# A change to a kernel

A Trainium2 kernel in raw Bass. Each change is traced through the code before it is run; then its result is given, and at the end why.

## The inputs

From the reference program:

~~~python
kernel_name = 'mk_adaln_d2_jaxref_r4_3f2461'
~~~

The reference program's inputs, by name, type and shape:

~~~text
L0_attn_query: float32 [8, 512, 256]
L0_attn_W_Q: float32 [16, 256, 1]
L0_attn_W_K: float32 [16, 256, 1]
L0_attn_W_V: float32 [16, 256, 64]
L0_attn_W_O: float32 [256, 64, 16]
L0_ffn_router_w: float32 [256, 4]
L0_ffn_router_b: float32 [4]
L0_ffn_w1: float32 [4, 256, 1024]
L0_ffn_w3: float32 [4, 256, 1024]
L0_ffn_w2: float32 [4, 1024, 256]
L0_c: float32 [8, 256]
L0_wmod: float32 [256, 1536]
L1_attn_w_qkvw: float32 [256, 1024]
L1_attn_w_out: float32 [256, 256]
L1_ffn_Wr: float32 [256, 8]
L1_ffn_br: float32 [8]
L1_ffn_W1: float32 [8, 256, 1024]
L1_ffn_W2: float32 [8, 1024, 256]
L1_c: float32 [8, 256]
L1_wmod: float32 [256, 1536]
~~~

## The kernel

This version passes the check below. Parts that the changes do not touch are left out, as marked.

~~~python
import math
import concourse.bass as bass
from concourse import mybir
fp32 = mybir.dt.float32
i32 = mybir.dt.int32
f16 = mybir.dt.float16
ALU = mybir.AluOpType
ACT = mybir.ActivationFunctionType
AX = mybir.AxisListType
B, S, D = 8, 512, 256
T = B * S
NT = T // 128
PI = math.pi
BIGW = 39680
# ... lines 15 to 21 stand in the diff
n_xn n_xa n_xT n_v n_hi n_lo pj_ps qk rl_ps qt seld nmr pm pm_d s_ps sm mx_ps e_ps e_sb vm vm_p vr rcp fin
# ... lines 23 to 26 left out
    def wait_ge(self, sem, n):
        if self.passed.get(sem, 0) < n:
            self.passed[sem] = n
            self.e.wait_ge(sem, n)
class Serial:
    def __init__(self, lane, sem, n):
        self.lane, self.sem, self.n = lane, sem, n
    def next(self):
        if self.n:
            self.lane.wait_ge(self.sem, self.n)
        self.n += 1
        return self.sem
# ... lines 39 to 43 left out
def shaped(v, shape):
    if len(shape) == 1:
        return v
    names = "abcdef"[:len(shape)]
    return v.rearrange(f"p ({' '.join(names)}) -> p {' '.join(names)}", **dict(zip(names[1:], shape[1:])))
def program(nc, x_in, wqk_in, wv_in, wo_in, rw_in, rb_in, w1_in, w3_in, w2_in, c0_in, m0_in,
# ... lines 50 to 52 left out
    with ctx:
        def sb(name, shape, dt=fp32):
            return ctx.enter_context(nc.sbuf_tensor(name, shape, dt))
        def dram(name, shape, dt=fp32):
            return nc.dram_tensor(name, shape, dt, kind="Internal").ap()
# ... lines 58 to 68 stand in the diff
        ident = sb("ident", [128, 128])
        ident16 = sb("ident16", [128, 128], f16)
        neg16 = sb("neg16", [128, 128], f16)
        tri = sb("tri", [128, 128], f16)
# ... lines 73 to 80 stand in the diff
        half_pi = sb("half_pi", [128, 1])
        bnst = sb("bnst", [128, 4, 6])
        pcol = sb("pcol", [128, 1])
        ps = [ctx.enter_context(nc.psum_tensor(f"ps{i}", [128, 512], fp32)) for i in range(8)]
        def view(off, *shape, dt=None, parts=128):
            n = math.prod(shape)
            words = n // 2 if dt == f16 else n
            assert off + words <= BIGW, (off, shape)
            v = BIG[0:parts, off:off + words]
            return shaped(v.bitcast(dt) if dt is not None else v, shape)
        class Area:
# ... lines 92 to 100 left out
            def pair(self, *shape):
# ... lines 102 to 104 left out
        def bank(i, *shape):
            return shaped(ps[i][:, 0:math.prod(shape)], shape)
        def bank16(i):
            return shaped(ps[i][:, 0:256].bitcast(f16), (4, 128))
        def bank_pair(i):
            return ps[i][:, :].bitcast(f16).rearrange("p (k t) -> p k t", k=4)
        def steps(n, depth, t):
            return [(k, t - k) for k in reversed(range(depth)) if 0 <= t - k < n]
        area = Area(22912)
# ... lines 114 to 129 stand in the diff
        assert lap <= 22912, lap
# ... lines 131 to 150 stand in the diff
        for i in range(NT):
# ... lines 152 to 156 left out
        class Moe:
            def __init__(self, l, E, CH, w_rt, b_rt, gated):
# ... lines 159 to 166 left out
                NS = self.NS
# ... lines 168 to 223 left out
        CV = [len(m.slabs) for m in M]
# ... lines 225 to 245 left out
        for l in range(2):
            NS = M[l].NS
            slot_base[l] = dict(
                hi=[0, 0, 0, 0] if l == 0 else [16 * len(range(k, M[0].NS, 4)) for k in range(4)],
# ... lines 250 to 254 left out
        area = Area(0)
        HF = [area.pair(2, 2048)]
        KQ = area(16, 128)
# ... lines 258 to 271 left out
        OF = area(16, 64)
        assert area.at <= 32768
        area = Area(33792)
        OI, OIT = area.ring(2, D), area.ring(2, 2, 2, 128, dt=f16)
        assert area.at <= 35584
        area = Area(35584)
        HF.append(area.pair(2, 2048))
        area = Area(36992)
# ... lines 280 to 307 left out
        NQ = 64
# ... lines 309 to 314 stand in the diff
            return (n % 2, n % 2) if n < N_IN else (2 + n % 4, 2 + n % 2)
# ... lines 316 to 327 left out
        LATE_RS = ((slice(0, 20), 24, 49, 51), (slice(24, 28), 24, 50, 52), (slice(20, 24), 28, 53, 54), (slice(28, 32), 32, 55, 56))
# ... lines 329 to 341 left out
        ov = out.rearrange("(t p) d -> p t d", p=128)
# ... lines 343 to 361 stand in the diff
                    sp.wait_ge(s["cv_lo"], at(l, "cv_lo") + c - 1)
                if c >= CV[l]:
# ... lines 364 to 370 left out
                x, n, src, k, hf = M[l].slabs[c]
                e.dma_start(shaped(st[c % 2], (k // 2, 2048 // k)),
                            src[:, hf * k // 2:(hf + 1) * k // 2, :]).then_inc(ld_cv[c % 2], 16)
            def convert_store(l, c):
# ... lines 375 to 385 left out
                x, n, src, k, hf = M[l].slabs[c]
# ... lines 387 to 389 left out
            def convert(l, c):
                if c == 0:
                    convert_load(l, 0)
# ... lines 393 to 401 stand in the diff
                    sp.wait_ge(st_cv[k], slot_base[l]["sv"] + 32 * (CV[l] // 2))
                e.dma_start(BIG16[:, i * n:(i + 1) * n], WD[l][:, i * n:(i + 1) * n]).then_inc(ld_ew, 16)
# ... lines 404 to 452 left out
            def heads_out(c):
                bh, ci = c // 4, c % 4
                for part, cut in enumerate(finish_cuts(c)):
                    sp.wait_ge(s["fin"], 2 * c + 2 * part + 2)
# ... lines 457 to 465 stand in the diff
                    sp.wait_ge(s["o_ps"], n - 3)
                k = out_slot(n)[0]
                e.dma_start(OI[k], OWv[out_tile(n)]).then_inc(ld_oi[k], 16)
# ... lines 469 to 528 left out
        def tensor(e):
            pe = Lane(e)
            def mm(o, lhsT, rhs, start, stop):
                return e.matmul(o, lhsT, rhs, start=start, stop=stop, skip_group_check=True)
            pe.wait_ge(s["konst"], 2)
            pe.wait_ge(s["silu"], 1)
            for l in range(2):
                for k in range(2):
                    last = e.transpose(pT[:, l, k, :], CS[:, l, k * 128:(k + 1) * 128], ident[0:8, 0:8])
# ... lines 538 to 544 stand in the diff
                    for k in range(2):
                        m = mm(pc[:, blk, :], WM[:, l, k, 128 * blk:128 * blk + 128], cT[:, l, k, :], k == 0, k == 1)
# ... lines 547 to 574 stand in the diff
                        pe.wait_ge(s["lo"], n + 1)
                        for kk in range(2):
                            for p, (a, w) in enumerate(HALVES):
                                m = mm(qkp[n // 16][:, n % 16, :], (hTh, hTl)[a][:, kk, n * 128:(n + 1) * 128], Wqk[w][:, kk, :],
                                       kk == 0 and p == 0, kk == 1 and p == 2)
                        m.then_inc(s["qk_ps"], 1)
                    if k == 2:
# ... lines 582 to 589 left out
                        m.then_inc(s["xT_ps"], 1)
            def vr_free(u):
# ... lines 592 to 598 stand in the diff
                    pe.wait_ge(s["kvf"], 4 * i + 2 * hf + 2)
                else:
                    pe.wait_ge(s["yg"], 2 * i + 1)
            def values(i):
                for hf in range(2):
# ... lines 604 to 606 left out
                    pe.wait_ge(s["lo"], i + 1)
                    for k in range(2):
                        for p, (a, w) in enumerate(HALVES):
                            m = mm(ps[4 + vr_no[u] % 2][:, :], (hTh, hTl)[a][:, k, i * 128:(i + 1) * 128],
# ... lines 611 to 628 stand in the diff
                    pe.wait_ge(s["hd"], i + 1)
                    if i:
                        pe.wait_ge(s["ht_lo"], 2 * (i - 1) + q + 1)
# ... lines 632 to 637 stand in the diff
            def heads_out(i):
                u = ("p", i, 0)
                vr_free(u)
                pe.wait_ge(s["w_lo"], 3)
                for j in range(8):
                    pe.wait_ge(s["ht_lo"], 2 * i + j // 4 + 1)
                    for p, (a, w) in enumerate(HALVES):
                        m = mm(ps[4 + vr_no[u] % 2][:, 0:256], HT[i % 2][a][:, j, :], Wo[w][:, j, :],
                               j == 0 and p == 0, j == 7 and p == 2)
                m.then_inc(s["pr_ps"], 1)
# ... lines 648 to 653 stand in the diff
                kv = KVP[i % 3]
                for j in range(2):
                    for hf in range(2):
                        for m2 in range(2):
# ... lines 658 to 663 left out
                if i % 4 != 3:
                    pe.wait_ge(s["rd"], 4 * i + 4)
                    for j in range(2):
                        for hf in range(2):
# ... lines 668 to 673 stand in the diff
            heads_out(NT - 1)
# ... lines 675 to 695 left out
            def scale_rows(l, g):
# ... lines 697 to 705 stand in the diff
                    m = gate(1, 0, ps[1 + p % 3][:, 256 * (b % 2):], b)
# ... lines 707 to 782 left out
            def second_experts():
                l, m_ = 1, M[1]
                NS = m_.NS
# ... lines 786 to 847 left out
            def gate_back(g):
                if g >= 3:
                    pe.wait_ge(s["cb_m"], at(1, "cb_m") + 4 * (g - 3) + 4)
                else:
                    pe.wait_ge(s["y"], at(1, "y") + M[1].NS)
# ... lines 853 to 858 stand in the diff
                if t in GATE_TICKS:
                    gate_pair(GATE_TICKS.index(t))
# ... lines 861 to 898 left out
            def turn_qk(c, bs):
                src = KQ.rearrange("p h (s f d) -> p d s f h", s=2, d=4)
# ... lines 901 to 1004 left out
        def vector(e):
            dve = Lane(e)
            def tt(o, a, b, op):
                return e.tensor_tensor(o, a, b, op)
            def moments(n, i):
                r = n % 4
                if n >= 4:
                    dve.wait_ge(s["bn"], 2 * (n - 4) + 2)
                e.bn_stats(bnst[:, r, :], X[:, i, :]).then_inc(s["bn"], 1)
                dve.wait_ge(s["bn"], 2 * n + 1)
                e.bn_aggr(stat[:, i, :], bnst[:, r, :]).then_inc(s["bn"], 1)
            def stats(n, i, var=None, dev=None):
                if var is None:
                    var, dev = stat[:, i - 3:i + 1, 1], rstd[:, i - 3:i + 1]
                moments(n, i)
                if n % 4 == 3:
                    g = n // 4
                    dve.wait_ge(s["bn"], 2 * n + 2)
                    e.tensor_scalar(dev, var, 1e-5, None, ALU.add).then_inc(s["rs_v"], 1)
                    dve.wait_ge(s["rs_a"], g + 1)
                    e.reciprocal(dev, dev).then_inc(s["rs_v"], 1)
            def xnorm(dst, i):
# ... lines 1027 to 1079 stand in the diff
                        dve.wait_ge(s["xT_ps"], n + 1)
                        dve.wait_ge(s["modc"], 2)
                        if n >= 5:
                            dve.wait_ge(s["lo"], n - 4)
                        for kk in range(2):
                            e.tensor_scalar(vr0[n % 5][:, kk, :], ps[6 + n % 2][:, kk * 128:(kk + 1) * 128], modT[:, 0, 2 + kk, b:b + 1],
                                            modT[:, 0, kk, b:b + 1], ALU.mult, ALU.add).then_inc(s["v_d"], 1)
                    if k == 0:
                        dve.wait_ge(s["rs_v"], 2 * (n // 4) + 2)
# ... lines 1089 to 1099 stand in the diff
                    for j, q in ((0, QC), (1, QS)):
# ... lines 1101 to 1126 stand in the diff
                    tt(HT[i % 2][1][:, 4 * q:4 * q + 4, :], ps[6 + q][:, :].rearrange("p (j n) -> p j n", j=4),
# ... lines 1128 to 1134 stand in the diff
                dve.wait_ge(s["yg"], 2 * i + 1)
                tt(X[:, i, :], X[:, i, :], YG0[i % 2], ALU.add).then_inc(s["yg"], 1)
                dve.wait_ge(s["yg"], 2 * i + 2)
# ... lines 1138 to 1144 stand in the diff
                for j, q in ((0, QC), (1, QS)):
                    for hf in range(2):
                        tt(heads_of(tm[:, j, hf * 512:hf * 512 + 512]), heads_of(ps[2 * j + hf][:, :]),
                           bc(q[:, i, 8 * hf:8 * hf + 8], 2, 64), ALU.mult).then_inc(s["rd"], 1)
                if i:
                    heads_lo(i - 1)
                if i + 2 < NT:
# ... lines 1152 to 1157 stand in the diff
            attended(NT - 1)
# ... lines 1159 to 1185 left out
            def routing(l):
                m_ = M[l]
                E, CH, NS = m_.E, m_.CH, m_.NS
# ... lines 1189 to 1442 left out
            def deviation(g):
                cut = LATE_RS[g][0]
                dve.wait_ge(s["bn"], 2 * (3 * NT + LATE_RS[g][1]))
                e.tensor_scalar(rstd[:, cut], stat[:, cut, 1], 1e-5, None, ALU.add).then_inc(s["rs_v"], 1)
            def factor(g):
                cut = LATE_RS[g][0]
# ... lines 1449 to 1488 left out
        def scalar(e):
            act = Lane(e)
            def copy(o, i):
                return e.activation(o, i, ACT.Copy)
            def root(g, dev):
                act.wait_ge(s["rs_v"], 2 * g + 1)
                e.activation(dev, dev, ACT.Sqrt).then_inc(s["rs_a"], 1)
            def row(i):
# ... lines 1497 to 1513 stand in the diff
                            act.wait_ge(s["v_d"], 2 * (n // 2) + 2)
                        else:
                            act.wait_ge(s["v_a"], 2 * (n // 2) + 2)
                        copy(hTh[:, :, n * 128:(n + 1) * 128], vr0[n % 5]).then_inc(s["hi"], 1)
                    if k == 3 and n % 2 == 0:
                        b = n // 4
                        act.wait_ge(s["xT_ps"], n + 1)
                        act.wait_ge(s["modc"], 2)
                        if n >= 5:
                            act.wait_ge(s["lo"], n - 4)
# ... lines 1524 to 1542 stand in the diff
                        cut = slice(hf * 512, hf * 512 + 512)
# ... lines 1544 to 1550 left out
                        copy(KVP[i % 3][0][:, j, cut], KVF[i % 2][:, j, cut]).then_inc(s["kv_hi"], 1)
            def heads_hi(i):
                for q in range(2):
# ... lines 1554 to 1561 stand in the diff
                    act.wait_ge(s["wug"], c - C_OUT + 1)
                else:
                    act.wait_ge(ld_cv[c % 2], slot_base[l]["cv"] + 16 * (c // 2 + 1))
                if c >= 2:
                    act.wait_ge(st_cv[c % 2], slot_base[l]["sv"] + 32 * (c // 2))
                st, pr = (M[0].st, M[0].hv) if l else (cv_st, cv_pr)
# ... lines 1568 to 1573 stand in the diff
                    heads_hi(i - 1)
                if i + 2 < NT:
# ... lines 1576 to 1583 stand in the diff
                act.wait_ge(ld_r, slot_base[l]["r"] + 32)
                copy(M[l].RW[0].rearrange(FLAT), M[l].RWf.rearrange(FLAT)).then_inc(s["rw_hi"], 1)
# ... lines 1586 to 1655 left out
            def second_experts():
                l, m_ = 1, M[1]
                NS = m_.NS
# ... lines 1659 to 1705 left out
            def merge_tick(t):
# ... lines 1707 to 1714 left out
                if 0 <= n < NT:
# ... lines 1716 to 1720 left out
                    for kk in range(2):
                        e.activation(vr1[n % 4][:, kk, :], ps[6 + n % 2][:, kk * 128:(kk + 1) * 128], ACT.Identity,
                                     bias=modT[:, 1, kk, b:b + 1], scale=modT[:, 1, 2 + kk, b:b + 1]).then_inc(s["n_v"], 1)
# ... lines 1724 to 1800 left out
            def late_root(g):
                act.wait_ge(s["rs_v"], LATE_RS[g][2])
                cut = rstd[:, LATE_RS[g][0]]
# ... lines 1804 to 1828 left out
        def gpsimd(e):
# ... lines 1830 to 1835 left out
            def tt(o, a, b, op):
                return e.tensor_tensor(o, a, b, op)
# ... lines 1838 to 1847 left out
            affine(tri[:, :], ALU.is_ge, 0.0, 0, [[1, 128]], -1).then_inc(k, 1)
            affine(stri[:, :], ALU.is_ge, 0.0, -1, [[1, 128]], -1).then_inc(k, 1)
            affine(atri[:, :], ALU.is_ge, 0.0, -1, [[-1, 128]], 1).then_inc(k, 1)
            affine(sel[:, :, :], ALU.not_equal, 1.0, 0, [[-1, 8], [0, 128]], 1).then_inc(k, 1)
# ... lines 1852 to 1858 stand in the diff
                        cut = slice(n * 128, (n + 1) * 128)
                        tt(hTl[:, :, cut], vr0[n % 5], hTh[:, :, cut], ALU.subtract).then_inc(s["lo"], 1)
            def spread_lo(i):
                for hf in range(2):
                    for j in range(2):
                        cut = slice(hf * 512, hf * 512 + 512)
# ... lines 1865 to 1867 left out
            def convert(l, c):
                pool.wait_ge(s["cv_hi"], at(l, "cv_hi") + c + 1)
                st, pr = (M[0].st, M[0].hv) if l else (cv_st, cv_pr)
                w = cv_width(l, c)
                tt(pr[c % 2][1][:, 0:w], st[c % 2][:, 0:w], pr[c % 2][0][:, 0:w], ALU.subtract).then_inc(s["cv_lo"], 1)
            spread_lo(0)
            spread_lo(1)
# ... lines 1875 to 1882 stand in the diff
# ... lines 1883 to 1894 left out
            def routing(l):
                m_ = M[l]
                NS = m_.NS
# ... lines 1898 to 1994 left out
            def values(q):
# ... lines 1996 to 2000 left out
                tt(PV[q % 2][:, 1, n:16, 0:4, :], bc(PV[q % 2][:, 1, n:16, 4, :], 2, 4), v[:, n:16], ALU.mult).then_inc(s["vm_p"], 1)
            def divide(c, part=0):
                cut = finish_cuts(c)[part]
# ... lines 2004 to 2010 stand in the diff
                pool.wait_ge(s["fin"], 2 * c + 2 * part + 1)
                tt(OF[:, cut], OF[:, cut], WT[c % 3][:, cut], ALU.mult).then_inc(s["fin"], 1)
# ... lines 2013 to 2068 left out
~~~

## The check

Each version is built for the chip and then run in the instruction-level simulator with its race detector on. The run must end, and the outputs must be finite and agree with the reference within bounds. A version can fail by a data race, a semaphore race, a deadlock, NaN or inf, wrong values, a read of memory that it has not written, or a refusal by the build. The simulator fills memory that was never written with NaN and refuses most reads of bytes that still belong to an earlier tile. The race detector takes semaphore waits and drains, with what follows from them, as order. Queue order serves between TensorE's matmuls and transposes, except in the row-tile case below; on another engine it does not order a compute instruction's write after an earlier compute instruction's read, whatever the distance. It also counts as data races, when nothing orders them, two engines on one PSUM bank and 32-partition quadrant, reads included; two matmuls from different row tiles of one tiling mode into one bank and quadrant; and two Pool instructions in which different Q7 cores both read or both write the same 16 partitions, the cores being counted from each operand's start partition. A wait on an engine's compute instruction covers its earlier compute instructions. Most reads of SBUF or PSUM bytes last written under another tensor's name are refused, padding included.

## Change 1, to the kernel above

~~~diff
--- before.py
+++ after.py
@@ -15,7 +15,7 @@
 HALVES = ((0, 0), (0, 1), (1, 0))
 FLAT = "p a b -> p (a b)"
 KONST = 15
-SIGNALS = """konst silu cT_ps cT modc_ps modc modr_ps modr modg gr_ps gr bn rs_v rs_a xn xT_ps v_a v_d hi lo qk_ps
+SIGNALS = """konst silu cT_ps cT modc_ps modc modr_ps modr modg mh_hi mh_lo gr_ps gr bn rs_v rs_a xn xT_ps v_a v_d hi lo qk_ps
 w_hi w_lo th ck_hi ck_lo kc_ps dn V_ps kvf kv_hi kv_lo cum cum_b rd hd hdT_ps ht_hi ht_lo pr_ps yg cv_hi cv_lo
 sc_ps hr hs_hi hs_hp hs_lo hT_ps hT lg_ps rw_hi rw_lo rt rt_a rt_p rt_ps it a1_a mp_ps
 tn_ps hTc up_ps su um uT_ps ut_hi ut_lo dn_ps y g_ps cb_a cb_s cb_m cb_x cb_y
@@ -58,11 +58,11 @@
         s = {n: ctx.enter_context(nc.semaphore(n)) for n in SIGNALS}
         def slots(name, n):
             return [ctx.enter_context(nc.semaphore(f"{name}{i}")) for i in range(n)]
-        ld_c, ld_w, ld_r, ld_aw, ld_ew, st_o = slots("ld_c", 1)[0], slots("ld_w", 1)[0], slots("ld_r", 1)[0], slots("ld_aw", 1)[0], slots("ld_ew", 1)[0], slots("st_o", 1)[0]
-        ld_x, ld_m = slots("ld_x", 4), slots("ld_m", 2)
+        ld_c, ld_w, ld_r, ld_aw, ld_ew, st_o = slots("ld_c", 1)[0], slots("ld_w", 2), slots("ld_r", 1)[0], slots("ld_aw", 1)[0], slots("ld_ew", 1)[0], slots("st_o", 1)[0]
+        ld_x, ld_m = slots("ld_x", 5), slots("ld_m", 3)
         ld_cv, st_cv = slots("ld_cv", 2), slots("st_cv", 2)
         st_hb, ld_hi, st_y, ld_yi = slots("st_hb", 4), slots("ld_hi", 4), slots("st_y", 2), slots("ld_yi", 3)
-        st_ow, ld_oi, ld_wu = slots("st_ow", 8), slots("ld_oi", 6), slots("ld_wu", 2)
+        st_ow, ld_oi, ld_wu = slots("st_ow", 2), slots("ld_oi", 6), slots("ld_wu", 2)
         X = sb("X", [128, NT, D])
         BIG = sb("BIG", [128, BIGW])
         BIG16 = BIG[:, :].bitcast(f16)
@@ -73,8 +73,8 @@
         atri = sb("atri", [128, 128], f16)
         stri = sb("stri", [128, 128], f16)
         ones = sb("ones", [128, 128], f16)
-        sel = sb("sel", [8, 8, 128])
-        MOD = sb("MOD", [8, 2, 6 * D])
+        sel = sb("sel", [8, 8, 128], f16)
+        MH = sb("MH", [8, 2, 2, 4 * D], f16)
         modT = sb("modT", [128, 2, 4, 8])
         stat = sb("stat", [128, NT, 2])
         rstd = sb("rstd", [128, NT])
@@ -114,16 +114,16 @@
         WM = area(2, 2, 6 * D)
         CS = area(2, D, parts=8)
         cT = area(2, 2, 8)
-        GT = area(2, 2, D, parts=8)
         wst = area(4160)
         xn0, vr0 = area.ring(6, D), area.ring(5, 2, 128)
         area = Area(0)
         hTh, hTl = area.pair(2, T)
         QC, QS, TH = area(NT, 32), area(NT, 32), area(NT, 32)
-        DN = TH[:, 0:16, :].rearrange("p a b -> p (a b)").rearrange("p (t n) -> p t n", n=16)
-        D2 = TH[:, 16:32, :].rearrange("p a b -> p (a b)").rearrange("p (t n) -> p t n", n=16)
         Wqk, Wv, Wo = area.pair(2, 32), area.pair(2, 1024), area.pair(8, D)
+        cv_at = area.at
         cv_st, cv_pr = area.ring(2, 1024), area.pairs(2, 1024)
+        MF0, GT = view(cv_at, 4 * D, parts=8), view(cv_at + 1024, 2, D, parts=8)
+        cks = view(cv_at + 2048, 2, 2, NT, 16, dt=f16)
         YG0 = area.ring(2, D)
         GB = area(8, D)
         lap = area.at
@@ -131,20 +131,22 @@
         area = Area(lap)
         KVF = area.ring(2, 2, 1024)
         KVP = area.pairs(3, 2, 1024)
-        cks = view(area.at, 2, 2, NT, 16, dt=f16)
         TM = area.ring(2, 2, 1024)
         HT = area.pairs(2, 8, 128)
-        gview = MOD.rearrange("b l (u v d) -> b l u v d", u=2, v=3)[:, :, :, 2, :]
-        cview = MOD.rearrange("b l (u v d) -> b l u v d", u=2, v=3)[:, :, :, 1, :]
+        MF = [MF0, area(4 * D, parts=8)]
         pT, pc = bank(0, 2, 2, 8), bank(4, 4, 8)
-        qkp = [bank(i, 16, 32) for i in (0, 5)]
-        cumb = [bank(2 + j, 8, 4, 16) for j in range(2)]
-        cumc, cums = bank(2, NT, 16), bank(3, NT, 16)
+        qkp = [bank(i, 16, 32) for i in (0, 3)]
+        cumb = [bank(i, 2, 4, 4, 16) for i in (0, 7)]
         weights0 = ((Wqk, 0, 64), (Wv, 64, 2112), (Wo, 2112, 4160))
-        ROWS = {3: (0, 0), 6: (0, 1), 8: (0, 2), 13: (1, 0), 15: (1, 1), 17: (1, 2)}
+        ROWS = {14: (0, 0), 16: (0, 1), 20: (1, 0), 22: (1, 1)}
         row_no = {lj: i for i, lj in enumerate(ROWS.values())}
+        T_COLUMNS, T_GATES, T_HALVES, T_GB = 18, 18, 26, (28, 29, 30, 31)
         A_TICKS = NT + 8
+        T_TANH, T_KEYS, T_SUMS, T_DIVIDE = 25, 27, 29, 31
+        AHEAD, C_FIRST = 5, 7
         GATE_TICKS = (6, 12, 18, 24)
+        def x_slot(i):
+            return i // 4 if i < 8 else 1 + i // 8
         def heads_of(ap):
             return ap.rearrange("p (h e) -> p h e", e=64)
         VR = [("v", 0, 0), ("v", 0, 1), ("v", 1, 0), ("v", 1, 1)]
@@ -309,6 +311,8 @@
         N_IN, N_LATE = 24, 28
         def finish_cuts(c):
             return (slice(0, 12), slice(12, 16)) if c == 7 else (slice(0, 16),)
+        def stored(c):
+            return 64 * (c // 2) + 64 * len(finish_cuts(c))
         def out_tile(n):
             return 4 * batch_of(n // 4) + n % 4
         def out_slot(n):
@@ -343,19 +347,22 @@
         def sync(e):
             sp = Lane(e)
             xv = x_in.rearrange("(t p) d -> p t d", p=128)
-            def load_x(i):
-                e.dma_start(X[:, 8 * i:8 * i + 8, :], xv[:, 8 * i:8 * i + 8, :]).then_inc(ld_x[i], 16)
+            def load_x(k, a, b):
+                e.dma_start(X[:, a:b, :], xv[:, a:b, :]).then_inc(ld_x[k], 16)
+            m0, m1 = (m.rearrange("(k p) n -> p k n", p=128) for m in (m0_in, m1_in))
             e.dma_start(CS[:, 0, :], c0_in).then_inc(ld_c, 16)
             e.dma_start(CS[:, 1, :], c1_in).then_inc(ld_c, 16)
-            load_x(0)
-            e.dma_start(WM[:, 0], m0_in.rearrange("(k p) n -> p k n", p=128)).then_inc(ld_m[0], 16)
-            load_x(1)
-            e.dma_start(shaped(wst[:, 0:64], (2, 32)), wqk_in.rearrange("(k p) n -> p k n", p=128)).then_inc(ld_w, 16)
-            e.dma_start(shaped(wst[:, 64:2112], (2, 1024)), wv_in.rearrange("(k p) n -> p k n", p=128)).then_inc(ld_w, 16)
-            e.dma_start(shaped(wst[:, 2112:4160], (8, 256)), wo_in.rearrange("(k p) n -> p k n", p=128)).then_inc(ld_w, 16)
-            load_x(2)
-            load_x(3)
-            e.dma_start(WM[:, 1], m1_in.rearrange("(k p) n -> p k n", p=128)).then_inc(ld_m[1], 16)
+            load_x(0, 0, 4)
+            e.dma_start(WM[:, 0, :, 0:512], m0[:, :, 0:512]).then_inc(ld_m[0], 16)
+            load_x(1, 4, 8)
+            load_x(2, 8, 16)
+            e.dma_start(shaped(wst[:, 0:64], (2, 32)), wqk_in.rearrange("(k p) n -> p k n", p=128)).then_inc(ld_w[0], 16)
+            load_x(3, 16, 24)
+            e.dma_start(WM[:, 0, :, 512:1536], m0[:, :, 512:1536]).then_inc(ld_m[1], 16)
+            load_x(4, 24, 32)
+            e.dma_start(shaped(wst[:, 64:2112], (2, 1024)), wv_in.rearrange("(k p) n -> p k n", p=128)).then_inc(ld_w[1], 16)
+            e.dma_start(WM[:, 1], m1).then_inc(ld_m[2], 16)
+            e.dma_start(shaped(wst[:, 2112:4160], (8, 256)), wo_in.rearrange("(k p) n -> p k n", p=128)).then_inc(ld_w[1], 16)
             def convert_load(l, c):
                 st = M[0].st if l else cv_st
                 if c >= 2:
@@ -393,9 +400,10 @@
                 if c + 1 < N_CV[l]:
                     convert_load(l, c + 1)
                 convert_store(l, c)
-            for i in range(NT):
-                if 2 <= i < 2 + CV[0]:
-                    convert(0, i - 2)
+            sp.wait_ge(s["mh_lo"], 2)
+            sp.wait_ge(s["kc_ps"], 2)
+            for c in range(CV[0]):
+                convert(0, c)
             def weights_in(l, i):
                 n = M[l].E * M[l].span // 32
                 for k in range(2):
@@ -457,9 +465,9 @@
                     for b in range(4):
                         r0 = (ci * 8 + bh * 4 + b) * 512
                         e.dma_start(OW[r0:r0 + 512, :].rearrange("(h t) f -> t h f", t=32)[:, cut, :],
-                                    OF[32 * b:32 * b + 32, cut, :]).then_inc(st_ow[c], 16)
+                                    OF[32 * b:32 * b + 32, cut, :]).then_inc(st_ow[c % 2], 16)
             def out_in(n):
-                sp.wait_ge(st_ow[n // 4], 64 * len(finish_cuts(n // 4)))
+                sp.wait_ge(st_ow[n // 4 % 2], stored(n // 4))
                 if 2 <= n < N_IN:
                     sp.wait_ge(s["o_ps"], n - 1)
                 if n >= N_LATE:
@@ -538,7 +546,7 @@
             last.then_inc(s["cT_ps"], 1)
             def mod_columns(l):
                 pe.wait_ge(s["cT"], 1)
-                pe.wait_ge(ld_m[l], 16)
+                pe.wait_ge(ld_m[2 * l], 16)
                 if l:
                     pe.wait_ge(s["modc"], 2)
                 for blk in range(4):
@@ -547,28 +555,48 @@
                 m.then_inc(s["modc_ps"], 1)
             def mod_rows(l, j):
                 n = row_no[l, j]
-                pe.wait_ge(ld_m[l], 16)
-                if n >= 3:
-                    pe.wait_ge(s["modr"], n - 2)
+                pe.wait_ge(ld_m[1 + l], 16)
+                if n >= 2:
+                    pe.wait_ge(s["modr"], n - 1)
                 for k in range(2):
-                    m = mm(ps[1 + j][0:8, :], cT[:, l, k, :], WM[:, l, k, 512 * j:512 * j + 512], k == 0, k == 1)
+                    m = mm(ps[1 + n % 2][0:8, :], cT[:, l, k, :], WM[:, l, k, 512 * (j + 1):512 * (j + 1) + 512], k == 0, k == 1)
                 m.then_inc(s["modr_ps"], 1)
+            def by_batch(o, l, cut, b):
+                mm(o, sel[0:8, b, :], MH[0:8, l, 0, cut], True, False)
+                return mm(o, sel[0:8, b, :], MH[0:8, l, 1, cut], False, True)
             def gate(l, which, o, b):
-                return mm(o[:, 0:256], sel[0:8, b, :], MOD[0:8, l, (2 + 3 * which) * D:(3 + 3 * which) * D], True, True)
+                return by_batch(o[:, 0:256], l, slice(3 * which * D, 3 * which * D + D), b)
+            def key_sums(h):
+                for j in range(2):
+                    pe.wait_ge(s["ck_lo"], 2 * h + j + 1)
+                    for m2 in range(2):
+                        s4 = cks[:, m2, j, 16 * h:16 * h + 16].rearrange("p (b c) n -> p b c n", c=4)
+                        mm(cumb[h][:, j], tri[:, :], s4, j == 0 and m2 == 0, False)
+                        for back in range(1, 4):
+                            for b in range(4):
+                                end = m2 == 1 and back == 3 and b == 3
+                                m = mm(cumb[h][:, j, b, back:4, :], ones[:, :], s4[:, b, 0:4 - back, :], False, end)
+                m.then_inc(s["kc_ps"], 1)
             mod_columns(0)
             for t in range(A_TICKS):
                 if t in ROWS:
                     mod_rows(*ROWS[t])
-                if t == 11:
+                if t == T_COLUMNS:
                     mod_columns(1)
-                if 24 <= t < 32:
-                    b = t - 24
+                if t in T_GB:
+                    p = T_GB.index(t)
+                    pe.wait_ge(s["mh_hi"], 1)
+                    pe.wait_ge(s["mh_lo"], 1)
+                    pe.wait_ge(s["modr"], 4)
+                    if p >= 2:
+                        pe.wait_ge(s["gr"], p - 1)
+                    for b in (2 * p, 2 * p + 1):
+                        m = gate(0, 0, ps[1 + p % 2][:, 256 * (b % 2):], b)
+                    m.then_inc(s["gr_ps"], 1)
+                if t == T_SUMS:
                     pe.wait_ge(s["konst"], KONST)
-                    pe.wait_ge(s["modg"], 6)
-                    pe.wait_ge(s["modr"], 6)
-                    if b >= 3:
-                        pe.wait_ge(s["gr"], b - 2)
-                    gate(0, 0, ps[1 + b % 3], b).then_inc(s["gr_ps"], 1)
+                    pe.wait_ge(s["th"], 3)
+                    key_sums(0)
                 for k, n in steps(NT, 9, t):
                     if k == 8:
                         pe.wait_ge(s["w_lo"], 1)
@@ -592,7 +620,6 @@
                 n = vr_no[u]
                 if n < 2:
                     pe.wait_ge(s["modc"], 4)
-                    pe.wait_ge(s["th"], 2)
                     return
                 kind, i, hf = VR[n - 2]
                 if kind == "v":
@@ -611,18 +638,6 @@
                                    Wv[w][:, k, hf * 512:hf * 512 + 512], k == 0 and p == 0, k == 1 and p == 2)
                     m.then_inc(s["V_ps"], 1)
             values(0)
-            pe.wait_ge(s["konst"], KONST)
-            pe.wait_ge(s["gr"], 8)
-            for j in range(2):
-                pe.wait_ge(s["ck_lo"], j + 1)
-                for m2 in range(2):
-                    s4 = cks[:, m2, j].rearrange("p (b c) n -> p b c n", c=4)
-                    mm(cumb[j], tri[:, :], s4, m2 == 0, False)
-                    for back in range(1, 4):
-                        for b in range(8):
-                            end = m2 == 1 and back == 3 and b == 7
-                            m = mm(cumb[j][:, b, back:4, :], ones[:, :], s4[:, b, 0:4 - back, :], False, end)
-            m.then_inc(s["kc_ps"], 1)
             values(1)
             def turn_heads(i):
                 for q in range(2):
@@ -632,6 +647,7 @@
                     else:
                         pe.wait_ge(s["v_a"], NT)
                         pe.wait_ge(s["v_d"], NT)
+                        pe.wait_ge(s["dn"], 12)
                     for j in range(4):
                         m = e.transpose(ps[6 + q][:, j * 128:(j + 1) * 128], TM[i % 2][:, 0, (4 * q + j) * 128:(4 * q + j + 1) * 128], ident[:, :])
                     m.then_inc(s["hdT_ps"], 1)
@@ -648,6 +664,8 @@
             for i in range(NT):
                 if i == 0:
                     pe.wait_ge(s["dn"], 6)
+                    pe.wait_ge(s["gr"], 4)
+                    pe.wait_ge(s["th"], 4)
                 else:
                     pe.wait_ge(s["rd"], 4 * i)
                 pe.wait_ge(s["kv_lo"], 4 * i + 4)
@@ -668,6 +686,10 @@
                             for m2 in range(2):
                                 m = mm(ps[2 * j + hf][:, :], atri[:, :], kv[m2][:, j, hf * 512:hf * 512 + 512], False, True)
                     m.then_inc(s["cum_b"], 1)
+                if i == 0:
+                    pe.wait_ge(s["v_a"], NT)
+                    pe.wait_ge(s["v_d"], NT)
+                    key_sums(1)
                 if i:
                     heads_out(i - 1)
             turn_heads(NT - 1)
@@ -697,9 +719,8 @@
                 b = row_tile(l, 4 * g) // 4
                 if g >= 2:
                     pe.wait_ge(s["hr"], at(l, "hr") + 8 * (g - 2) + 8)
-                mm(ps[4 + g % 2][:, :], sel[0:8, b, :], MOD[0:8, l, 3 * D:5 * D], True, True).then_inc(s["sc_ps"], 1)
+                by_batch(ps[4 + g % 2][:, :], l, slice(D, 3 * D), b).then_inc(s["sc_ps"], 1)
             def gate_pair(p):
-                pe.wait_ge(s["modg"], 12)
                 if p == 3:
                     pe.wait_ge(s["gb"], 1)
                 for b in (2 * p, 2 * p + 1):
@@ -853,6 +874,8 @@
                     pe.wait_ge(s["su"], at(1, "su") + 2 * M[1].NS)
                 gate(1, 1, ps[3 + g % 3], g).then_inc(s["g_ps"], 1)
             pe.wait_ge(s["yg"], 2 * NT)
+            pe.wait_ge(s["mh_hi"], 2)
+            pe.wait_ge(s["mh_lo"], 2)
             scale_rows(0, 0)
             for t in range(NT + 6):
                 pre_tick(0, t)
@@ -1027,53 +1050,56 @@
                 return e.tensor_scalar(dst, X[:, i, :], stat[:, i, 0:1], rstd[:, i:i + 1], ALU.subtract, ALU.mult)
             dve.wait_ge(s["cT_ps"], 1)
             e.tensor_copy(cT, pT).then_inc(s["cT"], 1)
-            for i in range(8):
-                dve.wait_ge(ld_x[0], 16)
-                stats(i, i)
             def mod_columns(l):
                 dve.wait_ge(s["modc_ps"], l + 1)
                 e.tensor_copy(modT[:, l, :, :], pc).then_inc(s["modc"], 1)
                 dve.wait_ge(s["modc"], 2 * l + 1)
                 e.tensor_scalar(modT[:, l, 2:4, :], modT[:, l, 2:4, :], 1.0, None, ALU.add).then_inc(s["modc"], 1)
-            def mod_gates(l):
-                c = Serial(dve, s["modg"], 6 * l)
-                dve.wait_ge(s["modr"], 3 * l + 3)
-                g = gview[:, l]
-                e.tensor_scalar(GT[:, l], g, -1.0, None, ALU.mult).then_inc(c.next(), 1)
-                n = c.next()
-                tt(GT[:, l], GT[:, l], g, ALU.max).then_inc(n, 1)
-                n = c.next()
-                e.tensor_scalar(GT[:, l], GT[:, l], 0.25, None, ALU.max).then_inc(n, 1)
-                n = c.next()
-                e.tensor_scalar(g, g, 0.0, 2.0, ALU.is_ge, ALU.mult).then_inc(n, 1)
-                n = c.next()
-                e.scalar_tensor_tensor(out=g, in0=g, scalar=-1.0, in1=GT[:, l], op0=ALU.add, op1=ALU.mult).then_inc(n, 1)
-                n = c.next()
-                e.tensor_scalar(cview[:, l], cview[:, l], 1.0, None, ALU.add).then_inc(n, 1)
-            def weight_lo(n):
-                pair, a, b = weights0[n]
-                dve.wait_ge(s["w_hi"], n + 1)
-                tt(pair[1].rearrange(FLAT), wst[:, a:b], pair[0].rearrange(FLAT), ALU.subtract).then_inc(s["w_lo"], 1)
+            def ahead(i):
+                g = i // 4
+                if i < NT:
+                    dve.wait_ge(ld_x[x_slot(i)], 16)
+                    moments(i, i)
+                if i % 4 == 3 and i < NT:
+                    dve.wait_ge(s["bn"], 2 * i + 2)
+                    e.tensor_scalar(rstd[:, i - 3:i + 1], stat[:, i - 3:i + 1, 1], 1e-5, None, ALU.add).then_inc(s["rs_v"], 1)
+                if i % 4 == 0 and 4 <= i <= NT:
+                    dve.wait_ge(s["rs_a"], g)
+                    e.reciprocal(rstd[:, i - 4:i], rstd[:, i - 4:i]).then_inc(s["rs_v"], 1)
+            def keys_lo(h):
+                cut = slice(16 * h, 16 * h + 16)
+                for j, src in ((0, QC), (1, QS)):
+                    dve.wait_ge(s["ck_hi"], 2 * h + j + 1)
+                    tt(cks[:, 1, j, cut], src[:, cut, 16:32], cks[:, 0, j, cut], ALU.subtract).then_inc(s["ck_lo"], 1)
+            def divide(h):
+                cut = slice(16 * h, 16 * h + 16)
+                cumc, cums = (cumb[h][:, j].rearrange("p b c n -> p (b c) n") for j in range(2))
+                dn, d2 = (TH[:, cut, :].rearrange(FLAT)[:, 256 * k:256 * k + 256].rearrange("p (t n) -> p t n", n=16) for k in range(2))
+                dve.wait_ge(s["kc_ps"], h + 1)
+                dve.wait_ge(s["th"], 3 * h + 3)
+                c = Serial(dve, s["dn"], 6 * h)
+                tt(dn, QC[:, cut, 0:16], cumc, ALU.mult).then_inc(c.next(), 1)
+                n = c.next()
+                tt(d2, QS[:, cut, 0:16], cums, ALU.mult).then_inc(n, 1)
+                n = c.next()
+                e.scalar_tensor_tensor(out=dn, in0=dn, scalar=1e-6, in1=d2, op0=ALU.add, op1=ALU.add).then_inc(n, 1)
+                n = c.next()
+                e.reciprocal(dn, dn).then_inc(n, 1)
+                n = c.next()
+                tt(QC[:, cut, 0:16], QC[:, cut, 0:16], dn, ALU.mult).then_inc(n, 1)
+                n = c.next()
+                tt(QS[:, cut, 0:16], QS[:, cut, 0:16], dn, ALU.mult).then_inc(n, 1)
+            for i in range(AHEAD):
+                ahead(i)
             mod_columns(0)
             for t in range(A_TICKS):
-                if t + 8 < NT:
-                    dve.wait_ge(ld_x[(t + 8) // 8], 16)
-                    stats(t + 8, t + 8)
-                if t - 1 in ROWS:
-                    l, j = ROWS[t - 1]
-                    n = row_no[l, j]
-                    dve.wait_ge(s["modr_ps"], n + 1)
-                    e.tensor_copy(MOD[:, l, 512 * j:512 * j + 512], ps[1 + j][0:8, :]).then_inc(s["modr"], 1)
-                if t == 12:
+                ahead(t + AHEAD)
+                if t == T_COLUMNS + 1:
                     mod_columns(1)
-                if t in (5, 8, 10):
-                    weight_lo((5, 8, 10).index(t))
-                if t in (20, 23):
-                    mod_gates((20, 23).index(t))
-                if 25 <= t < 33:
-                    b = t - 25
-                    dve.wait_ge(s["gr_ps"], b + 1)
-                    e.tensor_copy(GB[:, b, :], ps[1 + b % 3][:, 0:256]).then_inc(s["gr"], 1)
+                if t == T_KEYS:
+                    keys_lo(0)
+                if t == T_DIVIDE:
+                    divide(0)
                 for k, n in steps(NT, 9, t):
                     if k == 3 and n % 2:
                         b = n // 4
@@ -1089,11 +1115,6 @@
                         if n >= 6:
                             dve.wait_ge(s["xT_ps"], n - 5)
                         xnorm(xn0[n % 6], n).then_inc(s["xn"], 1)
-            dve.wait_ge(s["modg"], 12)
-            dve.wait_ge(s["qk_ps"], NT)
-            for j, src in ((0, QC), (1, QS)):
-                dve.wait_ge(s["ck_hi"], j + 1)
-                tt(cks[:, 1, j], src[:, :, 16:32], cks[:, 0, j], ALU.subtract).then_inc(s["ck_lo"], 1)
             def spread(i):
                 for hf in range(2):
                     dve.wait_ge(s["V_ps"], 2 * i + hf + 1)
@@ -1101,26 +1122,16 @@
                         if i >= 2:
                             dve.wait_ge(s["kv_lo"], 4 * (i - 2) + 2 * hf + j + 1)
                         cut = slice(hf * 512, hf * 512 + 512)
-                        dve.wait_ge(s["th"], 4)
+                        dve.wait_ge(s["th"], 3 if i < 16 else 6)
                         tt(heads_of(KVF[i % 2][:, j, cut]), heads_of(ps[4 + vr_no["v", i, hf] % 2][:, :]),
                            bc(q[:, i, 16 + 8 * hf:24 + 8 * hf], 2, 64), ALU.mult).then_inc(s["kvf"], 1)
+            dve.wait_ge(s["modc_ps"], 2)
+            dve.wait_ge(s["modr_ps"], 4)
             dve.wait_ge(s["w_lo"], 3)
             dve.wait_ge(s["lo"], NT)
             spread(0)
-            dve.wait_ge(s["kc_ps"], 1)
-            c = Serial(dve, s["dn"], 0)
-            tt(DN, QC[:, :, 0:16], cumc, ALU.mult).then_inc(c.next(), 1)
-            n = c.next()
-            tt(D2, QS[:, :, 0:16], cums, ALU.mult).then_inc(n, 1)
-            n = c.next()
-            e.scalar_tensor_tensor(out=DN, in0=DN, scalar=1e-6, in1=D2, op0=ALU.add, op1=ALU.add).then_inc(n, 1)
-            n = c.next()
-            e.reciprocal(DN, DN).then_inc(n, 1)
-            n = c.next()
-            tt(QC[:, :, 0:16], QC[:, :, 0:16], DN, ALU.mult).then_inc(n, 1)
-            n = c.next()
-            tt(QS[:, :, 0:16], QS[:, :, 0:16], DN, ALU.mult).then_inc(n, 1)
             spread(1)
+            keys_lo(1)
             def heads_lo(i):
                 for q in range(2):
                     dve.wait_ge(s["ht_hi"], 2 * i + q + 1)
@@ -1128,7 +1139,7 @@
                        HT[i % 2][0][:, 4 * q:4 * q + 4, :], ALU.subtract).then_inc(s["ht_lo"], 1)
             def attended(i):
                 dve.wait_ge(s["pr_ps"], i + 1)
-                dve.wait_ge(s["gr"], 8)
+                dve.wait_ge(s["gr"], 4)
                 if i >= 2:
                     dve.wait_ge(s["yg"], 2 * (i - 2) + 2)
                 tt(YG0[i % 2], ps[4 + vr_no["p", i, 0] % 2][:, 0:256], GB[:, i // 4, :], ALU.mult).then_inc(s["yg"], 1)
@@ -1138,7 +1149,7 @@
                 stats(NT + i, i)
             for i in range(NT):
                 dve.wait_ge(s["cum"], i + 1)
-                dve.wait_ge(s["dn"], 6)
+                dve.wait_ge(s["dn"], 6 if i < 16 else 12)
                 if i >= 2:
                     dve.wait_ge(s["hdT_ps"], 2 * (i - 2) + 2)
                 tm = TM[i % 2]
@@ -1152,6 +1163,8 @@
                     spread(i + 2)
                 dve.wait_ge(s["rd"], 4 * i + 4)
                 tt(tm[:, 0], tm[:, 0], tm[:, 1], ALU.add).then_inc(s["hd"], 1)
+                if i == 0:
+                    divide(1)
                 if i:
                     attended(i - 1)
             heads_lo(NT - 1)
@@ -1497,17 +1510,43 @@
                 return rstd[:, i - 3:i + 1]
             act.wait_ge(ld_c, 32)
             e.activation(CS, CS, ACT.Silu).then_inc(s["silu"], 1)
-            root(0, row(3))
-            root(1, row(7))
             def weight_hi(n):
                 pair, a, b = weights0[n]
-                act.wait_ge(ld_w, 48)
+                act.wait_ge(ld_w[min(n, 1)], 32 if n else 16)
                 copy(pair[0].rearrange(FLAT), wst[:, a:b]).then_inc(s["w_hi"], 1)
+            def keys(h):
+                cut = slice(16 * h, 16 * h + 16)
+                act.wait_ge(s["konst"], KONST)
+                act.wait_ge(s["qk_ps"], 16 * h + 16)
+                e.activation(TH[:, cut, :], qkp[h], ACT.Tanh).then_inc(s["th"], 1)
+                act.wait_ge(s["th"], 3 * h + 1)
+                e.activation(QC[:, cut], TH[:, cut], ACT.Sin, bias=half_pi[:, 0:1], scale=PI / 4).then_inc(s["th"], 1)
+                e.activation(QS[:, cut], TH[:, cut], ACT.Sin, scale=PI / 4).then_inc(s["th"], 1)
+                for j, src in ((0, QC), (1, QS)):
+                    act.wait_ge(s["th"], 3 * h + 2 + j)
+                    copy(cks[:, 0, j, cut], src[:, cut, 16:32]).then_inc(s["ck_hi"], 1)
+            def modulation_hi(l):
+                act.wait_ge(s["modg"], 6 * l + 6)
+                copy(MH[:, l, 0, :], MF[l]).then_inc(s["mh_hi"], 1)
+            root(0, row(3))
             for t in range(A_TICKS):
-                if t + 8 < NT and (t + 8) % 4 == 3:
-                    root((t + 8) // 4, row(t + 8))
-                if t in (5, 8, 10):
-                    weight_hi((5, 8, 10).index(t))
+                if t + AHEAD < NT and (t + AHEAD) % 4 == 3:
+                    root((t + AHEAD) // 4, row(t + AHEAD))
+                if t in (5, 16, 20):
+                    weight_hi((5, 16, 20).index(t))
+                if t - 1 in ROWS:
+                    l, j = ROWS[t - 1]
+                    n = row_no[l, j]
+                    act.wait_ge(s["modr_ps"], n + 1)
+                    copy(MF[l][:, 512 * j:512 * j + 512], ps[1 + n % 2][0:8, :]).then_inc(s["modr"], 1)
+                if t == T_HALVES:
+                    modulation_hi(0)
+                if t - 1 in T_GB:
+                    p = T_GB.index(t - 1)
+                    act.wait_ge(s["gr_ps"], p + 1)
+                    copy(GB[:, 2 * p:2 * p + 2, :].rearrange(FLAT), ps[1 + p % 2][:, :]).then_inc(s["gr"], 1)
+                if t == T_TANH:
+                    keys(0)
                 for k, n in steps(NT, 9, t):
                     if k == 4:
                         if n % 2:
@@ -1524,19 +1563,6 @@
                         for kk in range(2):
                             e.activation(vr0[n % 5][:, kk, :], ps[6 + n % 2][:, kk * 128:(kk + 1) * 128], ACT.Identity,
                                          bias=modT[:, 0, kk, b:b + 1], scale=modT[:, 0, 2 + kk, b:b + 1]).then_inc(s["v_a"], 1)
-            act.wait_ge(s["konst"], KONST)
-            for j in range(2):
-                act.wait_ge(s["qk_ps"], 16 * j + 16)
-                e.activation(TH[:, 16 * j:16 * j + 16, :], qkp[j], ACT.Tanh).then_inc(s["th"], 1)
-            act.wait_ge(s["th"], 2)
-            e.activation(QC, TH, ACT.Sin, bias=half_pi[:, 0:1], scale=PI / 4).then_inc(s["th"], 1)
-            e.activation(QS, TH, ACT.Sin, scale=PI / 4).then_inc(s["th"], 1)
-            act.wait_ge(s["modg"], 12)
-            act.wait_ge(s["w_lo"], 3)
-            act.wait_ge(s["lo"], NT)
-            for j, src in ((0, QC), (1, QS)):
-                act.wait_ge(s["th"], 3 + j)
-                copy(cks[:, 0, j], src[:, :, 16:32]).then_inc(s["ck_hi"], 1)
             def spread_hi(i):
                 for hf in range(2):
                     for j in range(2):
@@ -1554,8 +1580,6 @@
                     act.wait_ge(s["hdT_ps"], 2 * i + q + 1)
                     if i >= 2:
                         act.wait_ge(s["pr_ps"], i - 1)
-                    if i == 0:
-                        act.wait_ge(s["kc_ps"], 1)
                     copy(HT[i % 2][0][:, 4 * q:4 * q + 4, :], ps[6 + q][:, :].rearrange("p (j n) -> p j n", j=4)).then_inc(s["ht_hi"], 1)
             def convert(l, c):
                 if l and c >= C_OUT:
@@ -1568,6 +1592,7 @@
                 w = cv_width(l, c)
                 copy(pr[c % 2][0][:, 0:w], st[c % 2][:, 0:w]).then_inc(s["cv_hi"], 1)
             spread_hi(0)
+            keys(1)
             spread_hi(1)
             for i in range(NT):
                 if i:
@@ -1576,8 +1601,10 @@
                     spread_hi(i + 2)
                 if i and (i - 1) % 4 == 3:
                     root(8 + (i - 1) // 4, row(i - 1))
-                if 2 <= i < 2 + CV[0]:
-                    convert(0, i - 2)
+                if i == C_FIRST - 3:
+                    modulation_hi(1)
+                if C_FIRST <= i < C_FIRST + CV[0]:
+                    convert(0, i - C_FIRST)
             heads_hi(NT - 1)
             root(15, row(NT - 1))
             def router_hi(l):
@@ -1852,7 +1879,38 @@
             e.tensor_copy(ident16[:, :], ident[:, :]).then_inc(k, 1)
             e.tensor_scalar(neg16[:, :], ident[:, :], -1.0, None, ALU.mult).then_inc(k, 1)
             iota(pcol[:, :], [[0, 1]], 0, 1).then_inc(k, 1)
+            def weight_lo(n):
+                pair, a, b = weights0[n]
+                pool.wait_ge(s["w_hi"], n + 1)
+                tt(pair[1].rearrange(FLAT), wst[:, a:b], pair[0].rearrange(FLAT), ALU.subtract).then_inc(s["w_lo"], 1)
+            def gates(l, step):
+                g = MF[l].rearrange("b (v d) -> b v d", v=4)[:, 0:4:3, :]
+                c = Serial(pool, s["modg"], 6 * l + step)
+                pool.wait_ge(s["modr"], 2 * l + 2)
+                n = c.next()
+                if step == 0:
+                    o = e.tensor_scalar(GT, g, 0.0, 2.0, ALU.is_ge, ALU.mult)
+                elif step == 1:
+                    o = e.tensor_scalar(GT, GT, -1.0, None, ALU.add)
+                elif step == 2:
+                    o = tt(g, g, GT, ALU.mult)
+                elif step == 3:
+                    o = e.tensor_scalar(g, g, 0.25, None, ALU.max)
+                elif step == 4:
+                    o = tt(g, g, GT, ALU.mult)
+                else:
+                    o = e.tensor_scalar(MF[l][:, 2 * D:3 * D], MF[l][:, 2 * D:3 * D], 1.0, None, ALU.add)
+                o.then_inc(n, 1)
+            def modulation_lo(l):
+                pool.wait_ge(s["mh_hi"], l + 1)
+                tt(MH[:, l, 1, :], MF[l], MH[:, l, 0, :], ALU.subtract).then_inc(s["mh_lo"], 1)
             for t in range(A_TICKS):
+                if T_GATES <= t < T_GATES + 6:
+                    gates(0, t - T_GATES)
+                if t == T_HALVES + 1:
+                    modulation_lo(0)
+                if t in (6, 17, 21):
+                    weight_lo((6, 17, 21).index(t))
                 for st, n in steps(NT, 9, t):
                     if st == 6:
                         pool.wait_ge(s["hi"], n + 1)
@@ -1875,8 +1933,13 @@
             for i in range(NT):
                 if i + 2 < NT:
                     spread_lo(i + 2)
-                if 2 <= i < 2 + CV[0]:
-                    convert(0, i - 2)
+                if i < 3:
+                    gates(1, 2 * i)
+                    gates(1, 2 * i + 1)
+                if i == 4:
+                    modulation_lo(1)
+                if C_FIRST <= i < C_FIRST + CV[0]:
+                    convert(0, i - C_FIRST)
             def pre_tick(l, t):
                 m_ = M[l]
                 for st, i in steps(NT, 7, t):
@@ -2004,7 +2067,7 @@
                 o = OF.rearrange("p q (f d) -> p q f d", d=4)[:, cut]
                 pool.wait_ge(s["rcp"], c + part + 1)
                 if c >= 1:
-                    pool.wait_ge(st_ow[c - 1], 64)
+                    pool.wait_ge(st_ow[(c - 1) % 2], stored(c - 1))
                 tt(o, OB[c % 2][:, cut, :, 0:4], bc(OB[c % 2][:, cut, :, 4], 3, 4), ALU.mult).then_inc(s["fin"], 1)
             def weigh(c, part=0):
                 cut = finish_cuts(c)[part]
~~~

### Trace

1. Hunks in order.
- SIGNALS gains mh_hi and mh_lo.
- ld_w becomes 2, ld_x 5, ld_m 3 and st_ow 2 semaphores.
- MOD goes, MH (f16 halves) comes, sel becomes f16.
- GT, MF0 and cks move into the cv_st/cv_pr words; MF[1] follows HT.
- qkp moves to banks 0 and 3, cumb to banks 0 and 7; tick constants are new.
- `stored(c)` is added, x/m/w loads are split, and layer 0 conversion loads wait mh_lo 2 and kc_ps 2.
- PE: mod_rows on banks 1/2, by_batch, key_sums(h), T_GB pairs, new waits.
- DVE: ahead, keys_lo, divide(h).
- ACT: row copies, GB copies, keys(h), modulation_hi.
- Pool: weight_lo, gates, modulation_lo, conversions from tick 7, and divide on the shared st_ow.

2. Space. First area: hTh/hTl 8192, QC/QS/TH 3072, giving 11264; Wqk/Wv/Wo 64+2048+2048 gives cv_at=15424; cv_st and cv_pr 4096 gives 19520; YG0 512, GB 2048, lap=22080. Then KVF 4096 (26176), KVP 6144 (32320), TM 4096 (36416), HT 2048 (38464), MF[1] 1024 (39488). BIGW is 39680, so it fits by 192 words, 768 bytes. MH adds 8 KiB per partition (2·2·1024·2 bytes), sel drops by 2 KiB and MOD frees 12 KiB, so SBUF shrinks.

3. Overlap of the early area at 22912: WM to 29056, CS 29568, cT 29600, wst 33760, xn0 35296, vr0 36576. Does spread(0) write KVF (22080..26176) over a live WM? DVE waits `modc_ps` 2, `modr_ps` 4, `w_lo` 3 and `lo` NT first, which covers WM and cT on PE, wst on ACT and Pool, and xn0/vr0 through lo. KVP, TM and HT writers follow from that DVE work. MF[1] lies past 36576 and meets nothing earlier.

4. cv words. MF0 is 15424..16448, GT 16448..16960, cks 17472..18496. Could convert_load(0,0) hit a live MF0? SP waits mh_lo 2, a Pool instruction after every gates() and the first modulation_lo. Could convert's ACT write to cv_pr[0] hit cks? The DMA it waits on follows kc_ps 2, after the last key_sums read. Closed.

5. Statistics. ahead(3) adds eps (rs_v 1), ACT root(0) gives rs_a 1, ahead(4) waits `rs_a` 1 and takes the reciprocal (rs_v 2); xnorm(0) wants rs_v 2. Group 1: add at ahead(7), t=2; ACT t+5=7 roots it at t=2; reciprocal at ahead(8), t=3; xnorm(4) at t=4. Last: add at ahead(31), t=26; reciprocal at ahead(32), t=27; xnorm(28) at t=28. rs_v ends at 16, matching stats(NT+...). x_slot gives 0,1,2,3,4 at i=0,4,8,16,24, matching the loads.

6. Modulation rows. Ticks 14,16,20,22 write banks 1,2,1,2; n=2 waits modr 1, n=3 waits modr 2. Columns 512(j+1) give 512..1536, split m0 load ld_m[1]; layer 1 waits ld_m[2]. MF order is gate, shift, scale, gate: `[:, 0:4:3, :]` takes both gates, 2D:3D gets +1, scale_rows reads D..3D. The gate arithmetic is sign, times g, max 0.25, times sign, the old result. Serial starts at 6l+step, so each Pool step waits the previous one, and gates(1,0) waits modg 6 before reusing GT. All operands are SBUF, as Pool requires.

7. GB pairs. t=28..31 on PE write banks 1,2,1,2, waiting mh_hi 1, mh_lo 1, modr 4, then gr 1 and gr 2 for p=2,3. sel is written by Pool before mh_lo 1, so that wait covers it although KONST is awaited only at t=29. The second batch's start clears the bank's bits, but the Trainium skill's PSUM page says bits, not data, are cleared, and the first half is finished. ACT copies at t=29..32; attended waits gr 4.

8. Key sums. keys(0) at ACT t=25 waits qk_ps 16, produced at PE tick 23. keys_lo(0) is at t=27, key_sums(0) at t=29 waits th 3, so the Tanh read of bank 0 is over. Only j=0, m2=0 starts; j=1 finds clear bits and overwrites. Four batches of four tiles lie within each half, so splitting loses no cross-half sum. divide(0) at t=31 waits kc_ps 1 and th 3, so overwriting TH rows 0..15 follows both Sins. Second half uses th 4..6, ck_hi 3,4, dn 7..12.

9. Bank handoff. values banks 4/5: bank 4's pc is covered by modc 4; bank 5 has no former user now. cum at i=0 uses banks 0..3: dn 6, gr 4, th 4 cover bank 0, banks 1/2, and the Tanh read of bank 3. key_sums(1) takes bank 7 after v_a and v_d reach 32 (16 tiles times 2 each). turn_heads(0) waits dn 12, so bank 7 is free.

10. Is there a cycle around i=0? ACT keys(1) follows spread_hi(0) and needs only qk_ps 32. DVE keys_lo(1) needs that. PE cum(0) needs kv_lo 4, th 4, then rd 4 and ck_lo 4. DVE i=0 needs cum 1, then divide(1) needs kc_ps 2. If turn_heads(0) ran inside PE i=0 before key_sums(1), dn 12 would block; its call line is left out. The final `turn_heads(NT - 1)` and `heads_out(NT - 1)` after the loop show it lags one iteration, as `if i: heads_out(i - 1)` does. No printed cycle.

11. Conversions at i=7..7+CV[0]-1 require CV[0]≤25, otherwise ACT and Pool would skip some and SP would hang. The slab list is left out, so the printed lines show no fault. MF[1] is read at i=4 by ACT and Pool; its later users follow kv_lo of later tiles.

12. DMA semaphores. ld_w[1] takes two loads and is waited only at 32. st_ow[c%2]: stored(6)=256, stored(7)=192+128=320, true totals. Can c+2's stores mix with a wait for c? fin of c+2 needs Pool's divide(c+1), which waited stored(c), so c is complete before c+2 issues. The DMA page's warning on shared semaphores is met by that order.

13. Weights. weight_hi at 5,16,20 and weight_lo on Pool at 6,17,21; PE needs w_lo 1 at tick 8. wst reads finish before w_lo 3.

14. The riskiest new access is key_sums(1) and divide(1) in bank 7 against the head transposes, closed by `pe.wait_ge(s["dn"], 12)` and the v_a/v_d waits. Remaining doubt sits in the left-out CV[0] and call positions. The forecast is that the version passes.

Verdict before the run: it passes the check (chance of passing: 77 in 100).

### Result

The version passed the check.

## Why change 1 passed

A near version failed with a data race:

~~~text
RaceCondition: Single-core race (core 0)
READ(BIG) without proper synchronization with prior op WRITE(BIG) that updates ld_m2 to 16, but this READ only waited on ld_m2 >= 0. The prior op is SDMA packets on HWDGE queue of SP (qSPDynamicHW) engines 0,1,2,3,4,5,6,7,8,9,10,11,12,13,14,15 (#11 on engine 0).
Prior Instruction I-4037 :  SP DMACopy out=[dt.float32@BIG_set+25984:[[39680, 128], [1536, 2], [1, 1536]]] in=[dt.float32@in_m1_set:[[1536, 128], [196608, 2], [1, 1536]]] queue=qSPDynamicHW mode=Copy oob_is_err=True cce_op=AluOpType.bypass single_packet=False ant_dge_precooked=True  update:S[ld_m2]+=16
[cut]
~~~

From that version to this one:

~~~diff
--- before.py
+++ after.py
@@ -120,6 +120,4 @@
         hTh, hTl = area.pair(2, T)
         QC, QS, TH = area(NT, 32), area(NT, 32), area(NT, 32)
-        DN = TH[:, 0:16, :].rearrange("p a b -> p (a b)").rearrange("p (t n) -> p t n", n=16)
-        D2 = TH[:, 16:32, :].rearrange("p a b -> p (a b)").rearrange("p (t n) -> p t n", n=16)
         Wqk, Wv, Wo = area.pair(2, 32), area.pair(2, 1024), area.pair(8, D)
         cv_at = area.at
@@ -549,5 +547,5 @@
             def mod_columns(l):
                 pe.wait_ge(s["cT"], 1)
-                pe.wait_ge(ld_m[l], 16)
+                pe.wait_ge(ld_m[2 * l], 16)
                 if l:
                     pe.wait_ge(s["modc"], 2)
@@ -1077,7 +1075,7 @@
                 cut = slice(16 * h, 16 * h + 16)
                 cumc, cums = (cumb[h][:, j].rearrange("p b c n -> p (b c) n") for j in range(2))
-                dn, d2 = DN[:, cut], D2[:, cut]
+                dn, d2 = (TH[:, cut, :].rearrange(FLAT)[:, 256 * k:256 * k + 256].rearrange("p (t n) -> p t n", n=16) for k in range(2))
                 dve.wait_ge(s["kc_ps"], h + 1)
-                dve.wait_ge(s["th"], 6)
+                dve.wait_ge(s["th"], 3 * h + 3)
                 c = Serial(dve, s["dn"], 6 * h)
                 tt(dn, QC[:, cut, 0:16], cumc, ALU.mult).then_inc(c.next(), 1)
~~~

`WM` takes modulation weights by three loads on three semaphores: the first 512 columns of layer 0 on `ld_m[0]`, its other 1024 on `ld_m[1]`, all of layer 1 on `ld_m[2]`. The easiest break is the wait in `mod_columns(1)`. The line `pe.wait_ge(ld_m[2 * l], 16)` gives index 0 for layer 0 and 2 for layer 1, so the matmuls wait for the load that fills `WM[:, 1]`.

The near version kept `pe.wait_ge(ld_m[l], 16)`. At l = 1 that is the semaphore of layer 0's second part. Its message names the m1 load, `BIG_set+25984`, and 22912 + 2·1536 = 25984 is where `WM[:, 1]` starts. It reports a read that "only waited on ld_m2 >= 0". The reader is cut off; likely it is the first matmul of `mod_columns(1)` at tick 18. `mod_rows(1, 0)` does wait for `ld_m[2]`, but at tick 20, too late to cover tick 18.

The deciding rule comes from the message: a read of DMA-written bytes must be ordered after that DMA's completion, as the wait on its own semaphore `ld_m[2]` does here. The Trainium skill's DMA page agrees: one queue does not order completions, and only the full 16 shows that the data landed.

On a chip. No chip run of this version is shown, and a pass in the simulator leaves that open.

The trace in hindsight. The forecast was right. The trace did not close the risk that the near version hit: step 6 checks the `mod_rows` waits on `ld_m[1]` and `ld_m[2]`, and never quotes `ld_m[2 * l]` in `mod_columns`. Step 14 names bank 7 as the riskiest access instead. Its bank-7 argument holds: 16 tiles times 2 give 32 on both `v_a` and `v_d`, and `dn` 12 guards `turn_heads(0)`.

Step 10 inferred the place of the `turn_heads` calls and step 11 left CV[0] open; both rest on left-out lines. So does step 11's phrase on the later users of MF[1]. The pass settles that these doubts bring no deadlock or reported race in the simulator.

To carry over. When a change splits one load into several with a semaphore each, list every reader of the buffer and evaluate its semaphore index for each layer against the load that fills those bytes. A correct wait in a later reader does not cover an earlier one.
